# A change to a kernel

A Trainium2 kernel in raw Bass. Each change is traced through the code before it is run; then its result is given, and at the end why.

## The inputs

From the reference program:

~~~python
kernel_name = 'mk_cond_seq_d4_seqx_r4_7ec04a'
~~~

The reference program's inputs, by name, type and shape:

~~~text
x: float32 [4, 512, 256]
condB_gatescore: float32 [4]
itok_B_0_15: int32 [4]
itok_B_0_7: int32 [4]
itok_B_34_63: int32 [4]
fside_Bx16xSxS_0: float32 [4, 16, 512, 512]
mask_Bx1xSxS_bk0: bool [4, 1, 512, 512]
L0_cond_Wq: float32 [256, 256]
L0_cond_bq: float32 [256]
L0_cond_Wk: float32 [256, 256]
L0_cond_bk: float32 [256]
L0_cond_Wv: float32 [256, 256]
L0_cond_bv: float32 [256]
L0_cond_Wo: float32 [256, 256]
L0_cond_bo: float32 [256]
L0_cond_W1: float32 [256, 1024]
L0_cond_b1: float32 [1024]
L0_cond_W2: float32 [1024, 256]
L0_cond_b2: float32 [256]
L0_cond_gamma1: float32 [256]
L0_cond_beta1: float32 [256]
L0_cond_gamma2: float32 [256]
L0_cond_beta2: float32 [256]
L1_cond_down_W: float32 [64, 256]
L1_cond_down_b: float32 [64]
L1_cond_up_W: float32 [256, 64]
L1_cond_up_b: float32 [256]
L1_cond_expert_W: float32 [16, 64, 64]
L1_cond_expert_b: float32 [16, 64]
L1_cond_domain_emb: float32 [16, 64]
L1_cond_ln_gamma: float32 [256]
L1_cond_ln_beta: float32 [256]
L2_cond_Wi: float32 [8, 256, 1024]
L2_cond_bi: float32 [8, 1024]
L2_cond_Wo: float32 [8, 1024, 256]
L2_cond_bo: float32 [8, 256]
L2_cond_gamma: float32 [8, 256]
L2_cond_beta: float32 [8, 256]
L3_cond_W_ada: float32 [256, 512]
L3_cond_b_ada: float32 [512]
L3_cond_Wq: float32 [256, 256]
L3_cond_bq: float32 [256]
L3_cond_Wk: float32 [256, 256]
L3_cond_bk: float32 [256]
L3_cond_Wv: float32 [256, 256]
L3_cond_bv: float32 [256]
L3_cond_Wo: float32 [256, 256]
L3_cond_bo: float32 [256]
L3_cond_W1: float32 [256, 1024]
L3_cond_b1: float32 [1024]
L3_cond_W2: float32 [1024, 256]
L3_cond_b2: float32 [256]
L3_cond_g2: float32 [256]
L3_cond_beta2: float32 [256]
~~~

## The kernel

This version passes the check below. Parts that the changes do not touch are left out, as marked.

~~~python
from contextlib import ExitStack
import concourse.bass as bass
from concourse import mybir
P = 128
B, S, D, F = 4, 512, 256, 1024
H, DH = 16, 16
NT = S // P
ND = D // P
NF = F // P
A = 64
E16, E8 = 16, 8
GH = 4
NG = H // GH
HH = H // 2
UNITS = H * NT
QUADS = UNITS // GH
PT_RING = 8
ROW_RING = 16
BIAS_RING = 3
NEG = -1e30
PARTS_Q = 5
PARTS_K = 3
STACK = [(0, 2, 0, 0), (2, 3, 1, 0), (5, 3, 2, 0)]
ALU = mybir.AluOpType
ACT = mybir.ActivationFunctionType
AX_X = mybir.AxisListType.X
F32 = mybir.dt.float32
BF16 = mybir.dt.bfloat16
I32 = mybir.dt.int32
U8 = mybir.dt.uint8
TWO_PI = 6.283185307179586
PI_HI = 6.28125
PI_MID = round((TWO_PI - PI_HI) * 2 ** 23) / 2 ** 23
PI_LO = TWO_PI - PI_HI - PI_MID
PI_LIMIT = 3.1415925
ROUND = 12582912.0
RSQRT_MAGIC = 1597463007.0
ATTENTIONS = [(0, 0), (1, 0), (2, 0), (0, 1), (3, 0), (1, 1), (2, 1), (3, 1)]
ATT = {sl: a for a, sl in enumerate(ATTENTIONS)}
ALL_UNITS = UNITS * len(ATTENTIONS)
BIASED = {a: n for n, a in enumerate(a for a, (_, l) in enumerate(ATTENTIONS) if l == 1)}
TURN_LAG = 2
ACT_LAG = 3
VEC_LAG = 3
SUM_AT = 9
VALUES_AT = 7 + 2
SPREAD_AT = 13
SPREAD_COPY_AT = 14
NORM_AT = 15
OUT_AT = NORM_AT - 2 * GH + 1
EVENTS = []
def at(tick, engine, step, *args):
    EVENTS.append((tick, engine, step, args))
def plan_norm(t, s, k):
    for i in range(2):
        at(t + i, "v", "stats", s, k, i)
    for i in range(3):
        at(t + 2 + i, "v", "rsqrt", s, k, i)
    for i in range(2):
        if k in (3, 4, 5):
            at(t + 3 + i, "v", "apply", s, k, i)
            at(t + 5 + i, "v", "apply_late", s, k, i)
        else:
            at(t + 5, "v", "apply", s, k, i)
    if k == 1:
        at(t + 6, "p", "res_l0", s)
    if k == 6:
        at(t + 6, "p", "res_l3", s)
def plan_turn(t, s, k):
    at(t, "pe", "turn_tokens", s, k)
    at(t + 1, "v", "feature_half", s, k)
    at(t + 1, "a", "feature_half", s, k)
def plan_qkv(t, s, l):
    at(t, "pe", "qk", s, l, 0)
    at(t, "pe", "qk", s, l, 1)
    at(t + 3, "pe", "qk", s, l, 2)
    at(t + 3, "pe", "qk", s, l, 3)
    for i in range(4):
        u = t + 1 + 3 * (i // 2)
        at(u, "a", "hi", s, l, i)
        at(u + 1, "v", "rest", s, l, i)
        at(u + 1, "a", "mid", s, l, i)
        at(u + 2, "v", "lo", s, l, i)
    at(t + 4, "pe", "v", s, l, 0)
    at(t + 6, "pe", "v", s, l, 1)
    at(t + 5, "v", "v", s, l, 0)
    at(t + 7, "v", "v", s, l, 1)
def plan_ffn(t, s, f):
    for j, (dt, da) in enumerate(zip((0, 0, 1, 2, 2, 4, 4, 4), (1, 1, 3, 3, 3, 5, 5, 5))):
        at(t + dt, "pe", "hidden", s, f, j)
        at(t + da, "a", "gelu", s, f, j)
    for i in range(NT):
        at(t + 6 + i, "pe", "ff_out", s, f, i)
    at(t + 8, "v", "ff_add", s, f, 0)
    at(t + 10, "v", "ff_add", s, f, 1)
def plan_out(t, s, l):
    for i in range(2):
        at(t + i, "pe", "project", s, l, i)
        at(t + i + 1, "v", "residual", s, l, i)
def qkv0(t, s):
    plan_turn(t, s, 0)
    plan_qkv(t + 2, s, 0)
def block0(t, s):
    plan_turn(t, s, 1)
    plan_ffn(t + 2, s, 0)
    t += 13
    at(t, "pe", "turn_expert", s)
    plan_turn(t, s, 2)
    at(t + 1, "v", "expert", s)
    at(t + 2, "pe", "down", s)
    at(t + 2, "a", "down", s)
    at(t + 3, "pe", "expert", s)
    at(t + 3, "a", "expert", s)
    at(t + 4, "pe", "up", s)
    at(t + 4, "v", "up_add", s, 0)
    at(t + 5, "v", "up_add", s, 1)
def block2(t, s):
    plan_turn(t, s, 3)
    at(t + 1, "p", "res_l2", s)
    plan_ffn(t + 2, s, 1)
def qkv3(t, s):
    plan_turn(t, s, 4)
    plan_qkv(t + 2, s, 1)
def block3(t, s):
    plan_turn(t, s, 5)
    plan_ffn(t + 2, s, 2)
    at(t + 13, "a", "store", s)
def norm(k):
    return lambda t, s: plan_norm(t, s, k)
STACKS_AT = [(-2, -1)] + [(-28, 4)] * 6 + [(-12, 4)]
BESIDE = [
    [(0, norm(0), 1), (6, qkv0, 1), (24, norm(0), 2)],
    [(11, qkv0, 2), (11, norm(1), 0), (21, block0, 0), (40, norm(3), 0), (47, block2, 0), (60, norm(4), 0)],
    [(3, norm(5), 0), (11, qkv3, 0), (12, norm(1), 1), (21, block0, 1), (40, norm(3), 1), (47, block2, 1),
     (60, norm(0), 3)],
    [(11, qkv0, 3), (12, norm(1), 2), (21, block0, 2), (22, norm(4), 1), (29, norm(5), 1), (40, norm(3), 2)],
    [(11, qkv3, 1), (12, norm(6), 0), (21, block2, 2), (34, block3, 0), (34, norm(4), 2), (41, norm(5), 2)],
    [(11, qkv3, 2), (12, norm(1), 3), (21, block0, 3), (40, norm(3), 3)],
    [(11, block2, 3), (12, norm(6), 1), (24, block3, 1), (24, norm(4), 3), (31, norm(5), 3), (38, qkv3, 3)],
    [(11, norm(6), 2), (17, block3, 2)],
    [(11, norm(6), 3), (17, block3, 3)],
]
for _a, (_s, _l) in enumerate(ATTENTIONS):
    for _c, _t in enumerate(STACKS_AT[_a]):
        at(UNITS * _a + _t, "a", "stack", _s, _l, _c)
plan_norm(-16, 0, 0)
qkv0(-10, 0)
at(0, "v", "setup_angles")
at(0, "a", "setup_sin")
at(20, "v", "setup_silu")
at(21, "pe", "setup")
at(22, "v", "setup_weights")
for _a, _stages in enumerate(BESIDE):
    if _a:
        plan_out(UNITS * _a + OUT_AT, *ATTENTIONS[_a - 1])
    for _t, _plan, _s in _stages:
        _plan(UNITS * _a + _t, _s)
LAST = max(e[0] for e in EVENTS)
FIRST = min(e[0] for e in EVENTS)
def dense_steps(engine):
    steps = {}
    for t, e, step, args in EVENTS:
        if e == engine:
            steps.setdefault(t, []).append((step, args))
    return steps
def order(engine, step, key):
    found = sorted(((t, n, key(args)) for n, (t, e, st, args) in enumerate(EVENTS) if e == engine and st == step),
                   key=lambda x: x[:2])
    out = {}
    for _, _, k in found:
        out.setdefault(k, len(out))
    return out
TURN = order("pe", "turn_tokens", lambda a: a)
NTH = {(s, k): sum(1 for x in TURN if x[1] == k and TURN[x] < n) for (s, k), n in TURN.items()}
FFN = order("pe", "hidden", lambda a: a[:2])
QKV = order("pe", "qk", lambda a: a[:2])
OUTP = order("pe", "project", lambda a: a[:2])
QKV_BEFORE = {sf: sum(1 for t, e, st, a in EVENTS if e == "pe" and st == "qk" and a[2] == 0 and t < t0)
              for t0, sf in sorted((t, a[:2]) for t, e, st, a in EVENTS if e == "pe" and st == "hidden" and a[2] == 0)}
D2 = order("pe", "down", lambda a: a[0])
assert QKV == ATT and OUTP == ATT and all(D2[s] == s for s in range(B))
LOADS_A = 12
LOADS_B = 9 + 2 * 7 + 6 + 3 + 4 + 1
EXPERT_LOADS = 3
ROW_LOADS = 5
BIAS_TILES = QUADS * len(BIASED)
def build(nc, T, out):
    with ExitStack() as ctx:
        def sb(name, shape, dt=F32):
            return ctx.enter_context(nc.sbuf_tensor(name, shape, dt))
        def sem(name):
            return ctx.enter_context(nc.semaphore(name))
# ... lines 193 to 217 left out
        idx = sb("idx", [1, 2 * B], I32)
        xy = [sb(f"xy{i}", [P, NT, D]) for i in range(B)]
        x1 = sb("x1", [P, NT, D])
        h = sb("h", [P, NT, D])
# ... lines 222 to 255 left out
        q_dram = nc.dram_tensor("q_parts", (H, PARTS_Q, DH, S), BF16).ap()
        k_dram = nc.dram_tensor("k_parts", (H, PARTS_K, DH, S), BF16).ap()
        ada_dram = nc.dram_tensor("ada_rows", (B, 2 * D), F32).ap()
        bank = [ctx.enter_context(nc.psum_tensor(f"bank{i}", [P, S], F32)) for i in range(8)]
        score_bank, turn_bank, ctx_bank, dense_bank = bank[0:2], bank[2:4], bank[4], bank[5:8]
# ... lines 261 to 272 left out
        mask_neg = sem("mask_neg")
        w1_in = sem("w1_in")
        w2_in = sem("w2_in")
        bias_in = [sem(f"bias_in{i}") for i in range(BIAS_RING)]
        masked = sem("masked")
        tok = [sem(f"tok{k}") for k in range(6)]
        t_psum = sem("t_psum")
        hT_a = sem("hT_a")
        hT_v = sem("hT_v")
        qk_psum = sem("qk_psum")
        v_psum = sem("v_psum")
        hi_done = sem("hi_done")
        rest_done = sem("rest_done")
        mid_done = sem("mid_done")
        lo_done = sem("lo_done")
        parts_out = [sem(f"parts_out{i}") for i in range(4)]
        stack_in = [sem(f"stack_in{i}") for i in range(2)]
        v_done = sem("v_done")
        s_psum = sem("s_psum")
        max_done = sem("max_done")
        p_done = sem("p_done")
        pt_psum = sem("pt_psum")
        pt_a = sem("pt_a")
        pt_v = sem("pt_v")
        inv_done = sem("inv_done")
        ctx_psum = sem("ctx_psum")
        spread_psum = sem("spread_psum")
        spread_done = sem("spread_done")
        ctx_norm = sem("ctx_norm")
        wo_psum = sem("wo_psum")
        wo_done = sem("wo_done")
        f1_psum = sem("f1_psum")
        g_done = sem("g_done")
        f2_psum = sem("f2_psum")
        ff_done = sem("ff_done")
        res_pool = sem("res_pool")
        ad_psum = sem("ad_psum")
        ad_act = sem("ad_act")
        ad_wt = sem("ad_wt")
        vec = sem("vec")
        stored = sem("stored")
        ctx.enter_context(nc.allow_non_contiguous_dma(reason="vectors of a few hundred elements, features on the partitions"))
        block = ctx.enter_context(nc.Block())
        def unit(U):
            a, u = divmod(U, UNITS)
            l = ATTENTIONS[a][1]
            g, t, j = u // (NT * GH), u // GH % NT, u % GH
            return a, l, g, t, j, GH * g + j, (t + 1) * P if l == 0 else S
        def bias_tile(U):
            return BIASED[U // UNITS] * QUADS + U % UNITS // GH
        def prob_of(U):
            _, l, _, _, j, _, n = unit(U)
            return prob[:, U % 3, 0:n] if l == 0 else bias[:, bias_tile(U) % BIAS_RING, j, :]
        def res_count(s, layer):
            name, n = {0: ("res_l0", 2), 2: ("res_l2", 1), 3: ("res_l3", 1)}[layer]
            total = 0
            for _, _, step, args in sorted((t, i, st, a) for i, (t, e, st, a) in enumerate(EVENTS)
                                           if e == "p" and st.startswith("res")):
                total += 2 if step == "res_l0" else 1
                if step == name and args[0] == s:
                    return total
        def load_bias(eng, n):
            a = [x for x in BIASED if BIASED[x] == n // QUADS][0]
            g, t = divmod(n % QUADS, NT)
            src = T["fside_Bx16xSxS_0"][ATTENTIONS[a][0], g * GH:(g + 1) * GH, t * P:(t + 1) * P, :]
            eng.dma_start(bias[:, n % BIAS_RING, :, :], src.rearrange("h p k -> p h k")).then_inc(bias_in[n % BIAS_RING], 16)
        @block.sync
        def _(sp):
            sp.dma_start(xy[0][:], T["x"][0].rearrange("(t p) d -> p t d", p=P)).then_inc(x_in[0], 16)
            sp.dma_start(norm_w[0][:, 0:2], T["L0_cond_gamma1"].rearrange("(c p) -> p c", p=P)).then_inc(load_a, 16)
            sp.dma_start(norm_w[0][:, 2:4], T["L0_cond_beta1"].rearrange("(c p) -> p c", p=P)).then_inc(load_a, 16)
            sp.dma_start(wq[0][:], T["L0_cond_Wq"].rearrange("(c p) n -> p c n", p=P)).then_inc(load_a, 16)
            sp.dma_start(wk[0][:], T["L0_cond_Wk"].rearrange("(c p) n -> p c n", p=P)).then_inc(load_a, 16)
            for c in range(2):
                sp.dma_start(bqk[0][:, 2 * c:2 * c + 1], T["L0_cond_bq"][c * P:(c + 1) * P].unsqueeze(1)).then_inc(load_a, 16)
                sp.dma_start(bqk[0][:, 2 * c + 1:2 * c + 2], T["L0_cond_bk"][c * P:(c + 1) * P].unsqueeze(1)).then_inc(load_a, 16)
            sp.dma_start(wv[0][:], T["L0_cond_Wv"].rearrange("(c p) n -> p c n", p=P)).then_inc(load_a, 16)
            sp.dma_start(bv[0][:], T["L0_cond_bv"].partition_broadcast(P)).then_inc(load_a, 16)
            sp.dma_start(idx[:, 0:B], T["itok_B_0_15"].unsqueeze(0)).then_inc(load_a, 16)
            sp.dma_start(idx[:, B:2 * B], T["itok_B_0_7"].unsqueeze(0)).then_inc(load_a, 16)
            for s in range(1, B):
                sp.dma_start(xy[s][:], T["x"][s].rearrange("(t p) d -> p t d", p=P)).then_inc(x_in[s], 16)
            def weights(n, w1_src, w2_src):
                if n:
                    sp.wait_ge(f1_psum, NF * n)
                sp.dma_start(w1[:], w1_src.rearrange("(c p) n -> p c n", p=P)).then_inc(w1_in, 16)
                if n:
                    sp.wait_ge(f2_psum, 2 * n)
                sp.dma_start(w2[:], w2_src.rearrange("(c p) n -> p c n", p=P)).then_inc(w2_in, 16)
            def parts_to_dram(s, l):
                a = ATT[s, l]
                for i in range(4):
                    c, is_k = i // 2, i % 2
                    hs = slice(c * HH, (c + 1) * HH)
                    if a:
                        sp.wait_ge(stack_in[c], 96 * a)
                    sp.wait_ge(lo_done, 4 * a + i + 1)
                    dram, n = (k_dram, PARTS_K) if is_k else (q_dram, PARTS_Q)
                    for j in range(n):
                        sp.dma_start(dram[hs, j].rearrange("h d t -> h (d t)"),
                                     parts[i % 2][:, j % 3, :]).then_inc(parts_out[i], 16)
            def expert(s):
                if s:
                    sp.wait_ge(ad_act, 2 * s)
                e16 = sp.value_load(idx[0:1, s:s + 1], min_val=0, max_val=E16 - 1)
                sp.dma_start(exp_w[:], T["L1_cond_expert_W"][bass.ds(e16, 1)].rearrange("a o i -> (a o) i")).then_inc(expert_in, 16)
                sp.dma_start(exp_b[:, 0:1], T["L1_cond_expert_b"][bass.ds(e16, 1)].rearrange("a o -> o a")).then_inc(expert_in, 16)
                sp.dma_start(exp_b[:, 1:2], T["L1_cond_domain_emb"][bass.ds(e16, 1)].rearrange("a o -> o a")).then_inc(expert_in, 16)
            def rows(s):
                if s:
                    sp.wait_ge(hT_a, TURN[s - 1, 4] + 1)
                    sp.wait_ge(hT_v, TURN[s - 1, 4] + 1)
                else:
                    sp.wait_ge(ada_out, 16)
                e8 = sp.value_load(idx[0:1, B + s:B + s + 1], min_val=0, max_val=E8 - 1)
                sp.dma_start(b1[1][:], T["L2_cond_bi"][bass.ds(e8, 1)].rearrange("a (j p) -> p (a j)", p=P)).then_inc(rows_in, 16)
                for j, name in enumerate(["L2_cond_bo", "L2_cond_gamma", "L2_cond_beta"]):
                    sp.dma_start(l2row[:, j, :], T[name][bass.ds(e8, 1)].rearrange("a d -> (a d)").partition_broadcast(P)).then_inc(rows_in, 16)
                sp.dma_start(ada[:], ada_dram[s].partition_broadcast(P)).then_inc(rows_in, 16)
            def layer_0(s):
                weights(FFN[s, 0], T["L0_cond_W1"], T["L0_cond_W2"])
            def layer_2(s):
                e8 = sp.value_load(idx[0:1, B + s:B + s + 1], min_val=0, max_val=E8 - 1)
                weights(FFN[s, 1], T["L2_cond_Wi"][bass.ds(e8, 1)].rearrange("a d f -> (a d) f"),
                        T["L2_cond_Wo"][bass.ds(e8, 1)].rearrange("a d f -> (a d) f"))
            def layer_3(s):
                weights(FFN[s, 2], T["L3_cond_W1"], T["L3_cond_W2"])
            sp.wait_ge(load_a, 16 * LOADS_A)
            parts_to_dram(0, 0)
            layer_0(0)
            expert(0)
            parts_to_dram(1, 0)
            rows(0)
            sp.wait_ge(setup_v, SETUP_V)
            for n in range(BIAS_RING):
                load_bias(sp, n)
            parts_to_dram(2, 0)
            layer_2(0)
            expert(1)
            layer_0(1)
            rows(1)
            parts_to_dram(0, 1)
            layer_2(1)
            expert(2)
            layer_0(2)
            parts_to_dram(3, 0)
            layer_2(2)
            expert(3)
            rows(2)
            parts_to_dram(1, 1)
            layer_3(0)
            layer_0(3)
            rows(3)
            parts_to_dram(2, 1)
            layer_2(3)
            layer_3(1)
            parts_to_dram(3, 1)
            layer_3(2)
            layer_3(3)
        @block.gpsimd
        def _(pool):
            n_const = [0]
            def const(ins):
                n_const[0] += 1
                ins.then_inc(consts, 1)
                pool.wait_ge(consts, n_const[0])
            const(pool.memset(ident[:], 0.0))
            const(pool.affine_select(out=ident[:], in_=ident[:], compare_op=ALU.not_equal, fill=1.0, base=0,
                                     pattern=[[-1, P]], channel_multiplier=1))
            for l in range(2):
                const(pool.memset(wo[l][:], 0.0))
            assert n_const[0] == CONST_WO
            def late(dst, src):
                pool.dma_start(dst, src).then_inc(load_b, 16)
            late(tok_i, T["itok_B_34_63"].partition_broadcast(P))
            late(freq, T["freqs"].unsqueeze(1))
            const(pool.memset(identb[:], 0.0))
            const(pool.affine_select(out=identb[:], in_=identb[:], compare_op=ALU.not_equal, fill=1.0, base=0,
                                     pattern=[[-1, P]], channel_multiplier=1))
            const(pool.memset(causal[:], 0.0))
            const(pool.affine_select(out=causal[:], in_=causal[:], compare_op=ALU.is_ge, fill=NEG, base=0,
                                     pattern=[[-1, P]], channel_multiplier=1))
# ... lines 455 to 464 left out
            late(gate[:], T["condB_gatescore"].partition_broadcast(P))
            for l, name in enumerate(["L0", "L3"]):
                wo_rows = T[f"{name}_cond_Wo"].rearrange("(g j r) n -> j r g n", g=NG, j=GH)
                for j in range(GH):
# ... lines 469 to 495 left out
            def res(ins):
                pooled[0] += 1
                ins.then_inc(res_pool, 1)
                pool.wait_ge(res_pool, pooled[0])
            def res_l0(s):
                pool.wait_ge(tok[1], NT * NTH[s, 1] + NT)
                res(pool.tensor_tensor(x1[:], x1[:], xy[s][:], ALU.subtract))
                res(pool.tensor_tensor(x1[:], x1[:], b2[0][:].unsqueeze(1).broadcast_to([P, NT, D]), ALU.add))
            def res_l2(s):
                pool.wait_ge(rows_in, 16 * ROW_LOADS * (s + 1))
                pool.wait_ge(t_psum, TURN[s, 3] + 1)
                res(pool.tensor_tensor(xy[s][:], xy[s][:], l2row[:, 0:1, :].broadcast_to([P, NT, D]), ALU.add))
            def res_l3(s):
                pool.wait_ge(tok[5], NT * NTH[s, 5] + NT)
                res(pool.tensor_tensor(xy[s][:], xy[s][:], b2[1][:].unsqueeze(1).broadcast_to([P, NT, D]), ALU.add))
            def mask_load(m):
                pool.dma_start(maskraw[:, m % 2, :],
                               T["mask_Bx1xSxS_bk0"][m // NT, 0, m % NT * P:(m % NT + 1) * P, :]).then_inc(mask_in[m % 2], 16)
            def mask_term(m):
                pool.wait_ge(mask_in[m % 2], 16 * (m // 2 + 1))
                pool.tensor_scalar(negmask[:, m % NT, :], maskraw[:, m % 2, :], NEG, None, ALU.mult).then_inc(mask_neg, 1)
                pool.wait_ge(mask_neg, m + 1)
                if m + 2 < NT * B:
                    mask_load(m + 2)
            def mask_quad(n):
                pool.wait_ge(bias_in[n % BIAS_RING], 16 * (n // BIAS_RING + 1))
                b_n = bias[:, n % BIAS_RING, :, :]
                pool.tensor_tensor(b_n, b_n, negmask[:, n % NT:n % NT + 1, :].broadcast_to([P, GH, S]),
                                   ALU.add).then_inc(masked, 1)
                pool.wait_ge(masked, n + 1)
# ... lines 526 to 528 left out
            for U in range(FIRST, LAST + 1):
                V = U + MASK_AHEAD
# ... lines 531 to 538 left out
        def _(act):
            def exponentials(U):
                a, l, g, t, j, hd, n = unit(U)
                act.wait_ge(max_done, U + 1)
                if l == 0:
                    if U >= 3:
                        act.wait_ge(pt_psum, U - 2)
                    act.activation(prob_of(U), score_bank[U % 2][:, 0:n], ACT.Exp, bias=mrow[:, U % ROW_RING:U % ROW_RING + 1],
                                   accum_out=rsum[:, U % ROW_RING:U % ROW_RING + 1]).then_inc(p_done, 1)
                else:
                    act.activation(prob_of(U), prob_of(U), ACT.Exp, scale=-1.0, bias=mrow[:, U % ROW_RING:U % ROW_RING + 1],
                                   accum_out=rsum[:, U % ROW_RING:U % ROW_RING + 1]).then_inc(p_done, 1)
            def copy(U):
                a, l, g, t, j, hd, n = unit(U)
                act.wait_ge(pt_psum, U + 1)
                if U >= PT_RING:
                    act.wait_ge(ctx_psum, (U - PT_RING) // GH + 1)
                act.activation(pT[:, U % PT_RING, 0:n // P, :],
                               turn_bank[U % 2][:, 0:n].rearrange("p (k q) -> p k q", q=P),
                               ACT.Identity).then_inc(pt_a, 1)
                if U % GH == GH - 1 and a in BIASED and bias_tile(U) + BIAS_RING < BIAS_TILES:
                    load_bias(act, bias_tile(U) + BIAS_RING)
            def spread_copy(p):
                act.wait_ge(spread_psum, p + 1)
                if p:
                    act.wait_ge(ctx_norm, p)
                act.activation(spread[:], ctx_bank[:, 2 * P:4 * P], ACT.Identity).then_inc(spread_done, 1)
            def stack(s, l, c):
                a, hs = ATT[s, l], slice(c * HH, (c + 1) * HH)
                act.wait_ge(parts_out[2 * c], 16 * PARTS_Q * (a + 1))
                act.wait_ge(parts_out[2 * c + 1], 16 * PARTS_K * (a + 1))
                if a:
                    act.wait_ge(s_psum, UNITS * (a - 1) + UNITS // 2 * (c + 1))
                for r, k, q0, k0 in STACK:
                    rows = slice(r * DH, (r + k) * DH)
                    act.dma_start(qs[rows, hs, :],
                                  q_dram[hs, q0:q0 + k].rearrange("h p d t -> (p d) h t")).then_inc(stack_in[c], 16)
                    act.dma_start(ks[rows, hs, :],
                                  k_dram[hs, k0:k0 + k].rearrange("h p d t -> (p d) h t")).then_inc(stack_in[c], 16)
            def feature_half(s, k):
                act.wait_ge(t_psum, TURN[s, k] + 1)
                w = {0: 0, 1: 1, 5: 2}.get(k)
                if w is None:
                    act.activation(hT[:, 0, :], dense_bank[0][:], ACT.Identity).then_inc(hT_a, 1)
                else:
                    act.activation(hT[:, 0, :], dense_bank[0][:], ACT.Identity, scale=norm_w[w][:, 0:1],
                                   bias=norm_w[w][:, 2:3]).then_inc(hT_a, 1)
            def hi(s, l, i):
                a = ATT[s, l]
                act.wait_ge(qk_psum, 4 * a + i + 1)
                n = PARTS_K if i % 2 else PARTS_Q
                if i >= 2:
                    act.wait_ge(parts_out[i - 2], 16 * n * (a + 1))
                elif a:
                    act.wait_ge(parts_out[i + 2], 16 * n * a)
                act.activation(parts[i % 2][:, 0, :], dense_bank[QK_BANK[i]][:], ACT.Identity,
                               bias=bqk[l][:, i:i + 1]).then_inc(hi_done, 1)
            def mid(s, l, i):
                act.wait_ge(rest_done, 4 * ATT[s, l] + i + 1)
                act.activation(parts[i % 2][:, 1, :], rest[i % 2], ACT.Identity).then_inc(mid_done, 1)
            def gelu(s, f, j):
                n = FFN[s, f]
                if j == 0:
                    for i in (2, 3):
                        act.wait_ge(parts_out[i], 16 * (PARTS_K if i % 2 else PARTS_Q) * QKV_BEFORE[s, f])
                if f == 1 and j == 0:
                    act.wait_ge(rows_in, 16 * ROW_LOADS * (s + 1))
                act.wait_ge(f1_psum, NF * n + j + 1)
                act.activation(gT[:, j, :], dense_bank[FF_BANK[j]][:], ACT.Gelu_apprx_sigmoid if f == 2 else ACT.Gelu,
                               bias=b1[f][:, j:j + 1]).then_inc(g_done, 1)
            def down(s):
                act.wait_ge(ad_psum, 5 * D2[s] + 2)
                act.activation(aT, dense_bank[0][0:A, :], ACT.Gelu, bias=down_b[:]).then_inc(ad_act, 1)
            def expert(s):
                act.wait_ge(ad_psum, 5 * D2[s] + 3)
                act.wait_ge(ad_wt, 2 * D2[s] + 2)
                act.activation(eT[0:A, :], dense_bank[1][0:A, :], ACT.Identity, bias=exp_b[:, 2:3]).then_inc(ad_act, 1)
            def store(s):
                act.wait_ge(ff_done, 2 * FFN[s, 2] + 2)
                act.dma_start(out[s].rearrange("(t p) d -> p t d", p=P), xy[s][:]).then_inc(stored, 16)
            def setup_sin():
                act.wait_ge(setup_v, SETUP_ANGLES)
                act.activation(sin_t[:, 14:16, :], sin_t[:, 12:14, :], ACT.Sin).then_inc(setup_a, 1)
                act.wait_ge(setup_a, 1)
                act.activation(sin_t[:, 16:18, :], sin_t[:, 14:16, :], ACT.Exp, scale=-1.0).then_inc(setup_a, 1)
            steps = dense_steps("a")
            do = {"feature_half": feature_half, "stack": stack, "hi": hi, "mid": mid, "gelu": gelu, "down": down, "expert": expert,
                  "store": store, "setup_sin": setup_sin}
            act.wait_ge(load_a, 16 * LOADS_A)
            act.wait_ge(setup_v, SETUP_SCALE)
            for U in range(FIRST, max(LAST + 1, ALL_UNITS + NORM_AT)):
                V = U - ACT_LAG
# ... lines 631 to 634 left out
                V = U - SPREAD_COPY_AT
# ... lines 636 to 644 left out
        def _(v):
            n_setup = [0]
            def step(ins):
                n_setup[0] += 1
                ins.then_inc(setup_v, 1)
                v.wait_ge(setup_v, n_setup[0])
            count = [0]
            def link(ins):
                count[0] += 1
                ins.then_inc(vec, 1)
                v.wait_ge(vec, count[0])
            r = lambda i: sin_t[:, i, :]
            def setup_scale():
                v.wait_ge(load_a, 16 * LOADS_A)
                step(v.tensor_scalar(wq[0][:], wq[0][:], 0.25, None, ALU.mult))
                step(v.tensor_scalar(bqk[0][:, 0:4:2], bqk[0][:, 0:4:2], 0.25, None, ALU.mult))
                assert n_setup[0] == SETUP_SCALE
# ... lines 662 to 680 left out
            def setup_silu():
                v.wait_ge(setup_a, 2)
                step(v.tensor_scalar(sin_t[:, 18:20, :], sin_t[:, 16:18, :], 1.0, None, ALU.add))
                step(v.reciprocal(sin_t[:, 20:22, :], sin_t[:, 18:20, :]))
                step(v.tensor_tensor(sin_t[:, 22:24, :], sin_t[:, 20:22, :], sin_t[:, 14:16, :], ALU.mult))
                assert n_setup[0] == SETUP_SILU
            def setup_weights():
                v.wait_ge(setup_t, 3)
                step(v.tensor_tensor(ada4, dense_bank[0][0:B, :], b_ada, ALU.add))
                step(v.tensor_scalar(ada4[:, 0:D], ada4[:, 0:D], 1.0, None, ALU.add))
                assert n_setup[0] == SETUP_ADA
                step(v.tensor_copy(down_t[:], dense_bank[1][:, 0:ND * A].rearrange("p (c a) -> p c a", a=A)))
                step(v.tensor_copy(up_t[0:A, :], dense_bank[2][0:A, 0:D]))
                assert n_setup[0] == SETUP_V
            def state(s, k):
                return x1 if k == 1 else xy[s]
            def stats_of(s, k, i):
                if k == 0:
                    v.wait_ge(x_in[s], 16)
                for t in (2 * i, 2 * i + 1):
                    count[0] += 1
                    v.bn_stats(stats[:, t, :], state(s, k)[:, t, :]).then_inc(vec, 1)
            def rsqrt(s, k, i):
                var, bits, guess, sq = nwt[:, 0, :], nwt[:, 1, :], rstd[:], nwt[:, 2, :]
                if i == 0:
# ... lines 706 to 709 left out
                    v.wait_ge(vec, count[0])
                    link(v.tensor_scalar(var, mv[:, :, 1], 1e-12 if k == 4 else 1e-5, None, ALU.add))
                    link(v.tensor_scalar(bits.bitcast(I32), var.bitcast(I32), 1, None, ALU.logical_shift_right))
                    link(v.tensor_scalar(guess.bitcast(I32), bits.bitcast(I32), -1.0, RSQRT_MAGIC, ALU.mult, ALU.add))
                for _ in range((0, 2, 1)[i]):
                    link(v.tensor_tensor(sq, guess, guess, ALU.mult))
                    link(v.scalar_tensor_tensor(out=bits, in0=sq, scalar=-0.5, in1=var, op0=ALU.mult, op1=ALU.mult))
                    link(v.scalar_tensor_tensor(out=guess, in0=bits, scalar=1.5, in1=guess, op0=ALU.add, op1=ALU.mult))
            def norm_rows(k):
                return {3: (ln1[:, 0, :], ln1[:, 1, :]), 4: (l2row[:, 1, :], l2row[:, 2, :]),
                        5: (ada[:, 0:D], ada[:, D:2 * D])}[k]
            def apply(s, k, i):
# ... lines 722 to 725 left out
                else:
                    y = xy[s]
                    if k == 4:
                        v.wait_ge(rows_in, 16 * ROW_LOADS * (s + 1))
# ... lines 730 to 733 left out
            def apply_late(s, k, i):
                y = xy[s]
                v.wait_ge(vec, count[0])
                for t in (2 * i, 2 * i + 1):
# ... lines 738 to 746 left out
            def feature_half(s, k):
                v.wait_ge(t_psum, TURN[s, k] + 1)
                w = {0: 0, 1: 1, 5: 2}.get(k)
                if w is None:
                    v.tensor_copy(hT[:, 1, :], dense_bank[1][:]).then_inc(hT_v, 1)
                else:
                    v.tensor_scalar(hT[:, 1, :], dense_bank[1][:], norm_w[w][:, 1:2], norm_w[w][:, 3:4],
                                    ALU.mult, ALU.add).then_inc(hT_v, 1)
            def rest_of(s, l, i):
                v.wait_ge(hi_done, 4 * ATT[s, l] + i + 1)
                v.scalar_tensor_tensor(out=rest[i % 2], in0=dense_bank[QK_BANK[i]][:], scalar=bqk[l][:, i:i + 1],
                                       in1=parts[i % 2][:, 0, :], op0=ALU.add, op1=ALU.subtract).then_inc(rest_done, 1)
            def lo(s, l, i):
                v.wait_ge(mid_done, 4 * ATT[s, l] + i + 1)
                v.tensor_tensor(parts[i % 2][:, 2, :], rest[i % 2], parts[i % 2][:, 1, :],
                                ALU.subtract).then_inc(lo_done, 1)
            def values_out(s, l, i):
                a = ATT[s, l]
                if a < 2:
                    v.wait_ge(consts, CONSTS)
                v.wait_ge(v_psum, 2 * a + i + 1)
                for t in (2 * i, 2 * i + 1):
                    v.tensor_tensor(va[a % 2][:, t, :, 0:DH],
                                    dense_bank[V_BANK[i]][:, (t % 2) * D:(t % 2 + 1) * D].rearrange("p (h d) -> p h d", d=DH),
                                    bv[l][:].rearrange("p (h d) -> p h d", d=DH), ALU.add).then_inc(v_done, 1)
            def pairs(psum):
                return psum[:].rearrange("p (t d) -> p t d", d=D)
            def residual(s, l, i):
                v.wait_ge(wo_psum, 2 * ATT[s, l] + i + 1)
                tt = slice(2 * i, 2 * i + 2)
                dst = xy[s] if l else x1
                link(v.tensor_tensor(dst[:, tt, :], pairs(dense_bank[i]), xy[s][:, tt, :], ALU.add))
                v.tensor_tensor(dst[:, tt, :], dst[:, tt, :], bo[l][:].unsqueeze(1).broadcast_to([P, 2, D]),
                                ALU.add).then_inc(wo_done, 1)
                v.wait_ge(wo_done, 2 * ATT[s, l] + i + 1)
            def ff_add(s, f, i):
                n, tt = FFN[s, f], slice(2 * i, 2 * i + 2)
                if i == 0:
                    v.wait_ge(res_pool, res_count(s, (0, 2, 3)[f]))
                v.wait_ge(f2_psum, 2 * n + i + 1)
                psum = pairs(dense_bank[FF_OUT_BANK[i]])
                dst = xy[s] if f else x1
                v.tensor_tensor(dst[:, tt, :], psum, dst[:, tt, :], ALU.add).then_inc(ff_done, 1)
                v.wait_ge(ff_done, 2 * n + i + 1)
                if f == 0:
                    for t in (2 * i, 2 * i + 1):
                        v.scalar_tensor_tensor(out=xy[s][:, t, :], in0=x1[:, t, :], scalar=gate[:, s:s + 1],
                                               in1=xy[s][:, t, :], op0=ALU.mult, op1=ALU.add).then_inc(tok[2], 1)
                        v.wait_ge(tok[2], NT * NTH[s, 2] + t + 1)
            def expert(s):
                v.wait_ge(ad_psum, 5 * D2[s] + 1)
                v.tensor_copy(exp_wt[:], dense_bank[2][0:A, 0:A]).then_inc(ad_wt, 1)
                v.wait_ge(expert_in, 16 * EXPERT_LOADS * (s + 1))
                v.tensor_tensor(exp_b[:, 2:3], exp_b[:, 0:1], exp_b[:, 1:2], ALU.add).then_inc(ad_wt, 1)
            def up_add(s, i):
                v.wait_ge(ad_psum, 5 * D2[s] + 4 + i)
                tt = slice(2 * i, 2 * i + 2)
                link(v.tensor_tensor(xy[s][:, tt, :], pairs(dense_bank[UP_BANK[i]]), xy[s][:, tt, :], ALU.add))
            def maxima(U):
                a, l, g, t, j, hd, n = unit(U)
                m = mrow[:, U % ROW_RING:U % ROW_RING + 1]
                if l == 0:
                    v.wait_ge(s_psum, U + 1)
                    v.tensor_reduce(m, score_bank[U % 2][:, 0:n], AX_X, ALU.max, negate=True).then_inc(max_done, 1)
                else:
                    if j == 0:
                        v.wait_ge(masked, bias_tile(U) + 1)
                    v.wait_ge(s_psum, U + 1)
                    v.tensor_tensor_reduce(out=prob_of(U), in0=score_bank[U % 2][:], in1=prob_of(U), scale=-1.0,
                                           scalar=3e38, op0=ALU.add, op1=ALU.min, accum_out=m).then_inc(max_done, 1)
            def copy(U):
                a, l, g, t, j, hd, n = unit(U)
                v.wait_ge(pt_psum, U + 1)
                if U >= PT_RING:
                    v.wait_ge(ctx_psum, (U - PT_RING) // GH + 1)
                v.tensor_copy(pT[:, U % PT_RING, 0:n // P, :],
                              turn_bank[U % 2][:, 0:n].rearrange("p (k q) -> p k q", q=P)).then_inc(pt_v, 1)
            def invert(p):
                u = 2 * GH * p % ROW_RING
                v.wait_ge(p_done, 2 * GH * (p + 1))
                link(v.reciprocal(rinv[:], rsum[:, u:u + 2 * GH]))
                if p:
                    v.wait_ge(spread_psum, p)
                v.tensor_copy(rwide[:].rearrange("p w (j r) -> p (w j) r", r=32),
                              rinv[:].unsqueeze(2).broadcast_to([P, 2 * GH, 32])).then_inc(inv_done, 1)
            def normalize(p):
                a, w = p // (QUADS // 2), p % (QUADS // 2) * 2
                g, t = divmod(w, NT)
                if w == 0 and a:
                    v.wait_ge(wo_psum, 2 * a)
                v.wait_ge(spread_done, p + 1)
                v.tensor_tensor(ctxn[:, g, t * P:(t + 2) * P], ctx_bank[:, 0:2 * P], spread[:], ALU.mult).then_inc(ctx_norm, 1)
            steps = dense_steps("v")
            do = {"stats": stats_of, "rsqrt": rsqrt, "apply": apply, "apply_late": apply_late,
                  "feature_half": feature_half, "rest": rest_of, "lo": lo, "v": values_out, "residual": residual,
                  "ff_add": ff_add, "expert": expert, "up_add": up_add, "setup_angles": setup_angles,
                  "setup_silu": setup_silu, "setup_weights": setup_weights}
            setup_scale()
            for U in range(FIRST, max(LAST + 1, ALL_UNITS + NORM_AT + 1)):
                V = U - VEC_LAG
                if 0 <= V < ALL_UNITS and V % 2 == 0:
                    copy(V)
                if 0 <= U < ALL_UNITS:
                    maxima(U)
                V = U - SUM_AT
                if 0 <= V < ALL_UNITS and V % (2 * GH) == 0:
                    invert(V // (2 * GH))
                V = U - NORM_AT
                if 0 <= V < ALL_UNITS and V % (2 * GH) == 0:
                    normalize(V // (2 * GH))
                if U == 16:
                    v.wait_ge(load_b, 16 * LOADS_B)
                for name, args in steps.get(U, []):
                    do[name](*args)
        @block.tensor
        def _(pe):
            def dense_banks_free(upto):
                if upto["qkv"]:
                    pe.wait_ge(v_done, 4 * upto["qkv"])
                if upto["ffn"]:
                    pe.wait_ge(ff_done, 2 * upto["ffn"])
                if upto["out"]:
                    pe.wait_ge(wo_done, 2 * upto["out"])
                if upto["turn"]:
                    pe.wait_ge(hT_a, upto["turn"])
                    pe.wait_ge(hT_v, upto["turn"])
            issued = {"qkv": 0, "ffn": 0, "out": 0, "turn": 0}
            def turn_tokens(s, k):
                dense_banks_free(issued)
                src = h if k in (0, 1, 5) else xy[s]
                for t in range(NT):
                    pe.wait_ge(tok[k], NT * NTH[s, k] + t + 1)
                    for c in range(ND):
                        mm = pe.transpose(dense_bank[c][:, t * P:(t + 1) * P], src[:, t, c * P:(c + 1) * P], ident[:])
                mm.then_inc(t_psum, 1)
                issued["turn"] += 1
            def hT_ready(s, k):
                pe.wait_ge(hT_a, TURN[s, k] + 1)
                pe.wait_ge(hT_v, TURN[s, k] + 1)
            def qk(s, l, i):
                if i == 0:
                    hT_ready(s, 0 if l == 0 else 4)
                if l == 1 and i == 0:
                    pe.wait_ge(setup_p, 3)
                if i == 3:
                    pe.wait_ge(rest_done, 4 * ATT[s, l] + 1)
                w, c0 = (wk[l] if i % 2 else wq[l]), (i // 2) * P
                for c in range(ND):
                    mm = pe.matmul(dense_bank[QK_BANK[i]][:], w[:, c, c0:c0 + P], hT[:, c, :], start=c == 0, stop=c == ND - 1)
                mm.then_inc(qk_psum, 1)
            def v_rows(s, l, i):
                pe.wait_ge(rest_done, 4 * ATT[s, l] + i + 2)
                for t in (2 * i, 2 * i + 1):
                    for c in range(ND):
                        mm = pe.matmul(dense_bank[V_BANK[i]][:, (t % 2) * D:(t % 2 + 1) * D], hT[:, c, t * P:(t + 1) * P],
                                       wv[l][:, c, :], start=c == 0, stop=c == ND - 1)
                mm.then_inc(v_psum, 1)
                if i == 1:
                    issued["qkv"] += 1
            def project(s, l, i):
                if i == 0:
                    dense_banks_free(issued)
                    pe.wait_ge(ctx_norm, QUADS // 2 * (ATT[s, l] + 1))
                for t in (2 * i, 2 * i + 1):
                    for g in range(NG):
                        mm = pe.matmul(dense_bank[i][:, (t % 2) * D:(t % 2 + 1) * D], ctxn[:, g, t * P:(t + 1) * P],
                                       wo[l][:, g, :], start=g == 0, stop=g == NG - 1)
                mm.then_inc(wo_psum, 1)
                if i == 1:
                    issued["out"] += 1
            def hidden(s, f, j):
                n = FFN[s, f]
                if j == 0:
                    hT_ready(s, (1, 3, 5)[f])
                    pe.wait_ge(w1_in, 16 * (n + 1))
                if j >= 3:
                    pe.wait_ge(g_done, NF * n + j - 2)
                for c in range(ND):
                    mm = pe.matmul(dense_bank[FF_BANK[j]][:], w1[:, c, j * P:(j + 1) * P], hT[:, c, :],
                                   start=c == 0, stop=c == ND - 1)
                mm.then_inc(f1_psum, 1)
            def ff_out(s, f, t):
                n = FFN[s, f]
                if t == 0:
                    pe.wait_ge(w2_in, 16 * (n + 1))
                for j in range(NF):
                    if t == 0 and j in (0, 6, 7):
                        pe.wait_ge(g_done, NF * n + max(6, j + 1))
                    mm = pe.matmul(dense_bank[FF_OUT_BANK[t // 2]][:, (t % 2) * D:(t % 2 + 1) * D],
                                   gT[:, j, t * P:(t + 1) * P], w2[:, j, :], start=j == 0, stop=j == NF - 1)
                if t % 2:
                    mm.then_inc(f2_psum, 1)
                if t == NT - 1:
                    issued["ffn"] += 1
            def turn_expert(s):
                pe.wait_ge(expert_in, 16 * EXPERT_LOADS * (s + 1))
                pe.wait_ge(ff_done, 2 * FFN[s, 0] + 2)
                pe.transpose(dense_bank[2][0:A, 0:A], exp_w[:], ident[0:A, 0:A]).then_inc(ad_psum, 1)
            def down(s):
                hT_ready(s, 2)
                if not D2[s]:
                    pe.wait_ge(setup_v, SETUP_V)
                for c in range(ND):
                    mm = pe.matmul(dense_bank[0][0:A, :], down_t[:, c, :], hT[:, c, :], start=c == 0, stop=c == ND - 1)
                mm.then_inc(ad_psum, 1)
            def expert(s):
                pe.wait_ge(ad_act, 2 * D2[s] + 1)
                pe.wait_ge(ad_wt, 2 * D2[s] + 1)
                pe.matmul(dense_bank[1][0:A, :], exp_wt[:], aT, start=True, stop=True).then_inc(ad_psum, 1)
            def up(s):
                pe.wait_ge(ad_act, 2 * D2[s] + 2)
                for t in range(NT):
                    mm = pe.matmul(dense_bank[UP_BANK[t // 2]][:, (t % 2) * D:(t % 2 + 1) * D], eT[:, t * P:(t + 1) * P],
                                   up_t[:], start=True, stop=True)
                    if t % 2:
                        mm.then_inc(ad_psum, 1)
            def setup():
                dense_banks_free(issued)
                pe.wait_ge(load_b, 16 * LOADS_B)
                pe.wait_ge(setup_v, SETUP_SILU)
                for c in range(ND):
                    mm = pe.matmul(dense_bank[0][0:B, :], sin_t[:, 22 + c, :], w_ada[:, c, :], start=c == 0, stop=c == ND - 1)
                mm.then_inc(setup_t, 1)
                for c in range(ND):
                    mm = pe.transpose(dense_bank[1][:, c * A:(c + 1) * A], down_raw[:, c * P:(c + 1) * P], ident[0:A, 0:A])
                mm.then_inc(setup_t, 1)
                for c in range(ND):
                    mm = pe.transpose(dense_bank[2][0:A, c * P:(c + 1) * P], up_raw[:, c, :], ident[:])
                mm.then_inc(setup_t, 1)
            def scores(U):
                a, l, g, t, j, hd, n = unit(U)
                if U % (UNITS // 2) == 0:
                    pe.wait_ge(stack_in[hd // HH], 96 * (a + 1))
                if U >= 2:
                    pe.wait_ge(p_done if unit(U - 2)[1] == 0 else max_done, U - 1)
                mm = pe.matmul(score_bank[U % 2][:, 0:n], qs[:, hd, t * P:(t + 1) * P], ks[:, hd, 0:n],
                               start=True, stop=l == 1)
                if l == 0:
                    mm = pe.matmul(score_bank[U % 2][:, n - P:n], identb[:], causal[:], start=False, stop=True)
                mm.then_inc(s_psum, 1)
            def copied(U):
                pe.wait_ge(pt_v, (U + 1) // 2)
                if U // 2:
                    pe.wait_ge(pt_a, U // 2)
            def turn(U):
                a, l, g, t, j, hd, n = unit(U)
                pe.wait_ge(p_done, U + 1)
                if U >= 2:
                    copied(U - 1)
                for k in range(n // P):
                    mm = pe.transpose(turn_bank[U % 2][:, k * P:(k + 1) * P], prob_of(U)[:, k * P:(k + 1) * P], ident[:])
                mm.then_inc(pt_psum, 1)
            def values(w):
                a, l, g, t, _, _, n = unit(GH * w)
                copied(GH * (w + 1))
                if w % QUADS == 0:
                    pe.wait_ge(v_done, 4 * (a + 1))
                if w % 2 == 0 and w:
                    pe.wait_ge(ctx_norm, w // 2)
                for k in range(n // P):
                    for j in range(GH):
                        mm = pe.matmul(ctx_bank[32 * j:32 * (j + 1), w % 2 * P:(w % 2 + 1) * P], va[a % 2][:, k, GH * g + j, :],
                                       pT[:, (GH * w + j) % PT_RING, k, :], start=k == 0, stop=k == n // P - 1)
                mm.then_inc(ctx_psum, 1)
            def spread_sums(p):
                pe.wait_ge(inv_done, p + 1)
                if p:
                    pe.wait_ge(spread_done, p)
                for w in range(2):
                    mm = pe.transpose(ctx_bank[:, (2 + w) * P:(3 + w) * P], rwide[:, w, :], ident[:])
                mm.then_inc(spread_psum, 1)
            steps = dense_steps("pe")
            do = {"turn_tokens": turn_tokens, "qk": qk, "v": v_rows, "project": project, "hidden": hidden,
                  "ff_out": ff_out, "turn_expert": turn_expert, "down": down, "expert": expert, "up": up, "setup": setup}
            pe.wait_ge(consts, 2)
            pe.wait_ge(load_a, 16 * LOADS_A)
            pe.wait_ge(setup_v, SETUP_SCALE)
            for U in range(FIRST, max(LAST + 1, ALL_UNITS + NORM_AT + 1)):
# ... lines 1025 to 1028 left out
                V = U - TURN_LAG
                if 0 <= V < ALL_UNITS:
                    turn(V)
                V = U - VALUES_AT
                if 0 <= V < ALL_UNITS and V % GH == 0:
                    values(V // GH)
                V = U - SPREAD_AT
# ... lines 1036 to 1039 left out
QK_BANK = (2, 0, 1, 2)
V_BANK = (0, 1)
FF_BANK = (2, 0, 1, 2, 0, 1, 2, 0)
FF_OUT_BANK = (1, 2)
UP_BANK = (2, 0)
MASK_AHEAD = 4
CONST_WO = 4
CONSTS = CONST_WO + 7
SETUP_SCALE = 2
SETUP_ANGLES = SETUP_SCALE + 5 + 2 + 2 * 8
SETUP_SILU = SETUP_ANGLES + 3
SETUP_ADA = SETUP_SILU + 2
SETUP_V = SETUP_ADA + 2
_NAMES = ["x", "condB_gatescore", "itok_B_0_15", "itok_B_0_7", "itok_B_34_63", "fside_Bx16xSxS_0", "mask_Bx1xSxS_bk0"]
# ... lines 1054 to 1057 left out
def kernel(**inputs):
# ... lines 1059 to 1067 left out
    T = {n: nc.dram_tensor("in_" + n, a.shape, mybir.dt.from_np(a.dtype), kind="ExternalInput").ap()
         for n, a in arrays.items()}
    out = nc.dram_tensor("out_0", (B, S, D), F32, kind="ExternalOutput").ap()
# ... lines 1071 to 1074 left out
~~~

## The check

Each version is built for the chip and then run in the instruction-level simulator with its race detector on. The run must end, and the outputs must be finite and agree with the reference within bounds. A version can fail by a data race, a semaphore race, a deadlock, NaN or inf, wrong values, a read of memory that it has not written, or a refusal by the build. The simulator fills memory that was never written with NaN and refuses most reads of bytes that still belong to an earlier tile. The race detector takes semaphore waits and drains, with what follows from them, as order. Queue order serves between TensorE's matmuls and transposes, except in the row-tile case below; on another engine it does not order a compute instruction's write after an earlier compute instruction's read, whatever the distance. It also counts as data races, when nothing orders them, two engines on one PSUM bank and 32-partition quadrant, reads included; two matmuls from different row tiles of one tiling mode into one bank and quadrant; and two Pool instructions in which different Q7 cores both read or both write the same 16 partitions, the cores being counted from each operand's start partition. A wait on an engine's compute instruction covers its earlier compute instructions. Most reads of SBUF or PSUM bytes last written under another tensor's name are refused, padding included.

## Change 1, to the kernel above

~~~diff
--- before.py
+++ after.py
@@ -86,65 +86,65 @@
     at(t + 5, "v", "v", s, l, 0)
     at(t + 7, "v", "v", s, l, 1)
 def plan_ffn(t, s, f):
-    for j, (dt, da) in enumerate(zip((0, 0, 1, 2, 2, 4, 4, 4), (1, 1, 3, 3, 3, 5, 5, 5))):
+    for j, (dt, da) in enumerate(zip((0, 0, 1, 3, 3, 6, 6, 6), (1, 1, 4, 4, 4, 7, 7, 7))):
         at(t + dt, "pe", "hidden", s, f, j)
         at(t + da, "a", "gelu", s, f, j)
     for i in range(NT):
-        at(t + 6 + i, "pe", "ff_out", s, f, i)
-    at(t + 8, "v", "ff_add", s, f, 0)
-    at(t + 10, "v", "ff_add", s, f, 1)
+        at(t + 9 + i, "pe", "ff_out", s, f, i)
+    at(t + 11, "v", "ff_add", s, f, 0)
+    at(t + 13, "v", "ff_add", s, f, 1)
 def plan_out(t, s, l):
     for i in range(2):
         at(t + i, "pe", "project", s, l, i)
         at(t + i + 1, "v", "residual", s, l, i)
 def qkv0(t, s):
     plan_turn(t, s, 0)
-    plan_qkv(t + 2, s, 0)
+    plan_qkv(t + 3, s, 0)
 def block0(t, s):
     plan_turn(t, s, 1)
-    plan_ffn(t + 2, s, 0)
-    t += 13
+    plan_ffn(t + 3, s, 0)
+    t += 17
     at(t, "pe", "turn_expert", s)
     plan_turn(t, s, 2)
     at(t + 1, "v", "expert", s)
-    at(t + 2, "pe", "down", s)
-    at(t + 2, "a", "down", s)
-    at(t + 3, "pe", "expert", s)
-    at(t + 3, "a", "expert", s)
-    at(t + 4, "pe", "up", s)
-    at(t + 4, "v", "up_add", s, 0)
-    at(t + 5, "v", "up_add", s, 1)
+    at(t + 3, "pe", "down", s)
+    at(t + 3, "a", "down", s)
+    at(t + 5, "pe", "expert", s)
+    at(t + 5, "a", "expert", s)
+    at(t + 6, "pe", "up", s)
+    at(t + 6, "v", "up_add", s, 0)
+    at(t + 7, "v", "up_add", s, 1)
 def block2(t, s):
     plan_turn(t, s, 3)
     at(t + 1, "p", "res_l2", s)
-    plan_ffn(t + 2, s, 1)
+    plan_ffn(t + 3, s, 1)
 def qkv3(t, s):
     plan_turn(t, s, 4)
-    plan_qkv(t + 2, s, 1)
+    plan_qkv(t + 3, s, 1)
 def block3(t, s):
     plan_turn(t, s, 5)
-    plan_ffn(t + 2, s, 2)
-    at(t + 13, "a", "store", s)
+    plan_ffn(t + 3, s, 2)
+    at(t + 17, "a", "store", s)
 def norm(k):
     return lambda t, s: plan_norm(t, s, k)
-STACKS_AT = [(-2, -1)] + [(-28, 4)] * 6 + [(-12, 4)]
+STACKS_AT = [(-2, -1)] + [(-28, 4)] * 2 + [(-7, 4)] + [(-28, 4)] * 3 + [(-7, 4)]
 BESIDE = [
     [(0, norm(0), 1), (6, qkv0, 1), (24, norm(0), 2)],
-    [(11, qkv0, 2), (11, norm(1), 0), (21, block0, 0), (40, norm(3), 0), (47, block2, 0), (60, norm(4), 0)],
-    [(3, norm(5), 0), (11, qkv3, 0), (12, norm(1), 1), (21, block0, 1), (40, norm(3), 1), (47, block2, 1),
-     (60, norm(0), 3)],
-    [(11, qkv0, 3), (12, norm(1), 2), (21, block0, 2), (22, norm(4), 1), (29, norm(5), 1), (40, norm(3), 2)],
-    [(11, qkv3, 1), (12, norm(6), 0), (21, block2, 2), (34, block3, 0), (34, norm(4), 2), (41, norm(5), 2)],
-    [(11, qkv3, 2), (12, norm(1), 3), (21, block0, 3), (40, norm(3), 3)],
-    [(11, block2, 3), (12, norm(6), 1), (24, block3, 1), (24, norm(4), 3), (31, norm(5), 3), (38, qkv3, 3)],
+    [(11, qkv0, 2), (12, norm(1), 0), (22, block0, 0), (46, norm(3), 0), (53, block2, 0), (71, norm(4), 0)],
+    [(17, block0, 1), (11, norm(1), 1), (18, norm(5), 0), (41, qkv3, 0), (42, norm(3), 1), (52, block2, 1),
+     (53, norm(0), 3), (70, norm(4), 1)],
+    [(13, qkv0, 3), (13, norm(1), 2), (24, block0, 2), (25, norm(5), 1), (48, norm(3), 2)],
+    [(11, qkv3, 1), (12, norm(6), 0), (22, block2, 2), (39, block3, 0), (40, norm(4), 2), (47, norm(5), 2)],
+    [(11, qkv3, 2), (12, norm(1), 3), (22, block0, 3), (46, norm(3), 3)],
+    [(11, block2, 3), (12, norm(6), 1), (28, block3, 1), (29, norm(4), 3), (36, norm(5), 3), (45, qkv3, 3)],
     [(11, norm(6), 2), (17, block3, 2)],
     [(11, norm(6), 3), (17, block3, 3)],
 ]
 for _a, (_s, _l) in enumerate(ATTENTIONS):
     for _c, _t in enumerate(STACKS_AT[_a]):
         at(UNITS * _a + _t, "a", "stack", _s, _l, _c)
-plan_norm(-16, 0, 0)
-qkv0(-10, 0)
+plan_norm(-17, 0, 0)
+qkv0(-11, 0)
 at(0, "v", "setup_angles")
 at(0, "a", "setup_sin")
 at(20, "v", "setup_silu")
@@ -309,6 +309,7 @@
         ad_psum = sem("ad_psum")
         ad_act = sem("ad_act")
         ad_wt = sem("ad_wt")
+        up_done = sem("up_done")
         vec = sem("vec")
         stored = sem("stored")
         ctx.enter_context(nc.allow_non_contiguous_dma(reason="vectors of a few hundred elements, features on the partitions"))
@@ -410,9 +411,9 @@
             layer_2(0)
             expert(1)
             layer_0(1)
+            layer_2(1)
             rows(1)
             parts_to_dram(0, 1)
-            layer_2(1)
             expert(2)
             layer_0(2)
             parts_to_dram(3, 0)
@@ -801,7 +802,8 @@
             def up_add(s, i):
                 v.wait_ge(ad_psum, 5 * D2[s] + 4 + i)
                 tt = slice(2 * i, 2 * i + 2)
-                link(v.tensor_tensor(xy[s][:, tt, :], pairs(dense_bank[UP_BANK[i]]), xy[s][:, tt, :], ALU.add))
+                v.tensor_tensor(xy[s][:, tt, :], pairs(dense_bank[UP_BANK[i]]), xy[s][:, tt, :], ALU.add).then_inc(up_done, 1)
+                v.wait_ge(up_done, 2 * D2[s] + i + 1)
             def maxima(U):
                 a, l, g, t, j, hd, n = unit(U)
                 m = mrow[:, U % ROW_RING:U % ROW_RING + 1]
@@ -867,10 +869,12 @@
                     pe.wait_ge(ff_done, 2 * upto["ffn"])
                 if upto["out"]:
                     pe.wait_ge(wo_done, 2 * upto["out"])
+                if upto["up"]:
+                    pe.wait_ge(up_done, 2 * upto["up"])
                 if upto["turn"]:
                     pe.wait_ge(hT_a, upto["turn"])
                     pe.wait_ge(hT_v, upto["turn"])
-            issued = {"qkv": 0, "ffn": 0, "out": 0, "turn": 0}
+            issued = {"up": 0, "qkv": 0, "ffn": 0, "out": 0, "turn": 0}
             def turn_tokens(s, k):
                 dense_banks_free(issued)
                 src = h if k in (0, 1, 5) else xy[s]
@@ -960,6 +964,7 @@
                                    up_t[:], start=True, stop=True)
                     if t % 2:
                         mm.then_inc(ad_psum, 1)
+                issued["up"] += 1
             def setup():
                 dense_banks_free(issued)
                 pe.wait_ge(load_b, 16 * LOADS_B)
~~~

### Trace

1. Hunks in diff order.
 - `plan_ffn`: hidden and gelu ticks spread out; `ff_out` from t+9, `ff_add` at t+11 and t+13. Touches dense banks 0-2 and gT.
 - `plan_qkv`/`plan_ffn` start three ticks after the turn. The expert block starts at t+17, with down +3, expert +5, up +6, up_add +6 and +7. `store` moves to t+17.
 - `STACKS_AT`: attentions 3 and 7 get (-7, 4).
 - `BESIDE`: new starts, and in segment 2 qkv3(0) now follows block0(1). The first norm moves to -17 and the first qkv to -11.
 - Semaphore `up_done` is added.
 - SP: `layer_2(1)` moves before `rows(1)`.
 - `up_add` increments `up_done` instead of `vec`; PE waits on it in `dense_banks_free`; `issued["up"]` is new.

2. FFN, with hidden ticks 0,0,1,3,3,6,6,6 and gelu ticks 1,1,4,4,4,7,7,7. `pe.wait_ge(g_done, NF * n + j - 2)`: j=3 at 3 needs gelu 0 (tick 1); j=5 at 6 needs gelu 2 (4); j=7 at 6 needs gelu 4 (4). `FF_BANK` j=3 reuses bank 2 after gelu 0, and j=7 reuses bank 0 after gelu 4. `ff_out` 0 at 9 writes bank 1; `max(6, j + 1)` demands gelu 5, the last reader of bank 1. `ff_out` 2 in bank 2 comes after the g_done 8 wait at t == 0. `ff_add` 0 at 11 needs `ff_out` 1 (10), and `ff_add` 1 at 13 needs `ff_out` 3 (12). Every producer tick is no later than its consumer's.

3. Expert block, t = start+17. The last `ff_add` is at start+16, before `turn_expert` at start+17. down at +3 needs hT from +1. expert at +5 needs down's activation (+3) and `ad_wt` (+1). up at +6 needs act expert (+5). up writes banks 2 and 0; these were read by the `exp_wt` copy (covered by `ad_wt`) and by down's activation (covered by `ad_act`). Order closes.

4. The new neighbour: segment 2, block0(1) at 17. Turn 17, FFN from 20, `ff_add` at 31 and 33, expert block from 34, up and up_add 0 at 40, up_add 1 at 41. qkv3(0) turns at 41 into banks 0 and 1. Does it overwrite bank 0 while `up_add` 1 still reads it? `issued["up"]` is 2 after up(1), so `pe.wait_ge(up_done, 2 * upto["up"])` demands 4. D2[1] is 1, so `up_add` raises `up_done` to 3, then 4. Both reads are over before the transposes. Bank 2, written by qk later, is covered too.

5. Does that wait close a cycle? PE tick 41 (global 169) waits for VectorE's tick 169. Ahead of its steps VectorE runs `maxima(169)`, which needs scores(169); `invert(20)`, which needs spread 19 at PE tick 165; and p_done 168. copy(166) needs turn(166), PE tick 168. There is a cycle only if PE runs its dense steps before scores(169). That loop part is left out in two pieces. The printed tick rules are strict elsewhere, so this is the one same-tick wait. What is printed shows VectorE's own loop putting steps last, and four lines omitted after `V = U - SPREAD_AT`, room for the spread call and the steps. No printed line shows a cycle, and the order is the open risk.

6. Other turns against earlier users. Segment 1: qkv0(2) at 11 has v rows up to tick 21, block0(0) turns at 22; its up_add is at 45 and 46, norm(3) stats at 46 and 47 after them in list order; block2 at 53, `ff_add` 1 at 69, which is tick 5 of segment 2, before project at 8. Segment 2: qkv3(0) values at 51, block2(1) at 52, `ff_add` 1 at 68, tick 4 of segment 3. Segment 3: qkv0(3) ends at 23, block0(2) at 24. Segment 4: 21/22, then 38/39. Segment 6: `ff_add` 27, block3 28; `ff_add` 44, qkv3(3) 45. All clear.

7. Norm buffers. norm(4,0) at 71 runs in segment 2 at ticks 7-13, while norm(1,1) starts at 11. Are `stats` or `rstd` clobbered? stats(1,1) at 11 follows rsqrt(4,0,0) at 9, whose reads of `stats` precede linked instructions. At tick 13 apply_late(4,0,1) was planned in segment 1 and so runs first. rsqrt(1,1,0) writes `guess` only after several `link` waits, which cover the earlier read. Whether apply_late reads `mv` is in lines left out. norm(4,1) occupies ticks 6-12 of segment 3 and norm(1,2) starts at 13; the other norms do not overlap.

8. h and x1. norm(0,3) writes h at 58 of segment 2; turn(3,0) reads it at 13 of segment 3; norm(1,2) writes h at 18. x1 for sample 1 is written at 9 and 10 of segment 2, and block0(0) finished with it at 39 of segment 1.

9. Removing `link` from `up_add`: is xy's next read still ordered? `v.wait_ge(up_done, 2 * D2[s] + i + 1)` follows directly, so bn_stats sees completed data. `count[0]` and `vec` stay in step because both lost the same increments. `up_done` has one incrementing engine, each increment waited for, so no ambiguous count arises.

10. SP order. `layer_2(1)`, n=3, waits f1_psum 24 and f2_psum 6: (1,0) ends its outputs at 32 of segment 2. `rows(1)` waits TURN[0,4] at 41. Then `parts_to_dram(0,1)` meets lo at 47 and needs stack_in 288, attention 2's second stack at tick 4. block2(1) at 52 has weights and rows, both already queued. layer_0(2) waits for (1,1), finished at tick 3 of segment 3; `parts_to_dram(3,0)` follows for qkv0(3) at 13. rows(2) needs turn (1,4), segment 4 tick 11, and norm(4,2) comes at 40. No circular wait.

11. Stacks. Attention 3 at -7 is tick 57 of segment 2: lo parts were ready by 50, and s_psum 160 is met at tick 31 of that segment. Its second half, at tick 4 of segment 3, serves unit 32. Attention 7: qkv3(3) at 45, lo by 54, stack at 57; `layer_3(1)` ahead of its parts in the SP queue needs only block2(3). -28 would have preceded the projection. gelu for (1,1) waits parts_out of attention 3, whose stores need no later step. va[1] for attention 3 was last read by attention 1, whose values ended before project at tick 8. The first qkv at -11 keeps lo at -2 and the stacks at -2 and -1.

12. Weighing: the riskiest access is the turn at tick 41 of segment 2 over bank 0 read by `up_add`; the `up_done` wait closes it. The remaining doubt is the same-tick order of scores and dense steps on PE, and the unseen norm lines. No fault follows from printed code, so the forecast is a pass.

Verdict before the run: it passes the check (chance of passing: 77 in 100).

### Result

The version passed the check.

## Why change 1 passed

A near version failed with a data race:

~~~text
PsumBankConflict: PSUM bank conflict (core 0): DVE READ(bank5) and the earlier PE WRITE(bank5) both use PSUM bank 5, partitions 0-31, and nothing orders them: the earlier instruction is PE instruction #1513 and engine DVE is only synchronized with PE instructions through #1500.
Prior Instruction I-10154 :  PE Matmult wait:S[tok4]>=4 out=[dt.float32@bank5_set+384:[[512, 128], [1, 128]]] in=[dt.float32@ident_set:[[128, 128], [1, 128]], dt.float32@xy0_set+768:[[1024, 128], [1, 128]]] start_tensor_calc=True stop_tensor_calc=True is_transpose=True tile_size=(128, 128) tile_position=(0, 0) 
[cut]
~~~

From that version to this one:

~~~diff
--- before.py
+++ after.py
@@ -310,4 +310,5 @@
         ad_act = sem("ad_act")
         ad_wt = sem("ad_wt")
+        up_done = sem("up_done")
         vec = sem("vec")
         stored = sem("stored")
@@ -802,5 +803,6 @@
                 v.wait_ge(ad_psum, 5 * D2[s] + 4 + i)
                 tt = slice(2 * i, 2 * i + 2)
-                link(v.tensor_tensor(xy[s][:, tt, :], pairs(dense_bank[UP_BANK[i]]), xy[s][:, tt, :], ALU.add))
+                v.tensor_tensor(xy[s][:, tt, :], pairs(dense_bank[UP_BANK[i]]), xy[s][:, tt, :], ALU.add).then_inc(up_done, 1)
+                v.wait_ge(up_done, 2 * D2[s] + i + 1)
             def maxima(U):
                 a, l, g, t, j, hd, n = unit(U)
@@ -868,8 +870,10 @@
                 if upto["out"]:
                     pe.wait_ge(wo_done, 2 * upto["out"])
+                if upto["up"]:
+                    pe.wait_ge(up_done, 2 * upto["up"])
                 if upto["turn"]:
                     pe.wait_ge(hT_a, upto["turn"])
                     pe.wait_ge(hT_v, upto["turn"])
-            issued = {"qkv": 0, "ffn": 0, "out": 0, "turn": 0}
+            issued = {"up": 0, "qkv": 0, "ffn": 0, "out": 0, "turn": 0}
             def turn_tokens(s, k):
                 dense_banks_free(issued)
@@ -961,4 +965,5 @@
                     if t % 2:
                         mm.then_inc(ad_psum, 1)
+                issued["up"] += 1
             def setup():
                 dense_banks_free(issued)
~~~

The place most easily broken is segment 2, tick 41. `block0(1)` starts at 17, so `up_add(1, 1)` reads `dense_bank[0]` (`UP_BANK[1]` is 0) at 17 + 17 + 7 = 41, the tick at which `turn_tokens(0, 4)` writes the same bank.

The near version ordered that turn only by `v_done`, `ff_done`, `wo_done`, `hT_a`, `hT_v` and its `tok[4]` waits, none of them raised by `up_add`. Its message names PE transposing `xy0` into `bank5`, which is `dense_bank[0]`, under `S[tok4]>=4`: sample 0's turn 4. The DVE instruction is cut; likely it is `up_add(1, 1)`.

Here `issued["up"]` is 2 after `up(1)`, so `pe.wait_ge(up_done, 2 * upto["up"])` demands 4, reached only when both reads of sample 1 are finished. In the kernel before the change, the next turn after `up(1)` was `turn_tokens(1, 3)`; the statistics of `norm(3)` read what `up_add` wrote, so its `tok[3]` waits protected the bank.

The deciding rule is in the message and the PSUM page of the Trainium skill alike: two engines on one bank and quadrant need ordering.

The trace in hindsight. Step 4 decided it: the bank 0 overlap at tick 41 and `up_done` reaching 4.

Step 5 is false in "this is the one same-tick wait": `up` and `up_add` 0 share t + 6, and PE and ScalarE share ticks for `down` and `expert`. Step 8 is false in "finished with it at 39": the last `ff_add` of `block0(0)` is at 22 + 3 + 13 = 38.

Steps 5 and 7 leaned on left-out lines: the order of PE's dense steps, and `apply_late`. The pass settles in the simulator that no cycle forms and that `apply_late`'s accesses are ordered; it shows nothing about the chip.

To carry over. When a schedule change makes another sample's work the bank's next writer after a PSUM read, check that the writer's waits cover that read, directly or through what follows from them, since a data dependency of the old neighbour may have been the only order.
